# A change to a kernel

A Trainium2 kernel in raw Bass. Each change is traced through the code before it is run; then its result is given, and at the end why.

## The inputs

From the reference program:

~~~python
kernel_name = 'mk_dlrm_tower_d1_rec_r8_1f33e9'
~~~

The reference program's inputs, by name, type and shape:

~~~text
dense_ctx: float32 [512, 16]
ids: int32 [512, 32]
tbl_0: float32 [1250, 16]
tbl_1: float32 [1250, 16]
tbl_2: float32 [1250, 16]
tbl_3: float32 [125000, 16]
tbl_4: float32 [1000, 16]
tbl_5: float32 [125000, 16]
tbl_6: float32 [1000, 16]
tbl_7: float32 [1000, 16]
tbl_8: float32 [1250, 16]
tbl_9: float32 [1000, 16]
tbl_10: float32 [1000, 16]
tbl_11: float32 [125000, 16]
tbl_12: float32 [12500, 16]
tbl_13: float32 [125000, 16]
tbl_14: float32 [1000, 16]
tbl_15: float32 [1000, 16]
tbl_16: float32 [12500, 16]
tbl_17: float32 [1250, 16]
tbl_18: float32 [1250, 16]
tbl_19: float32 [1250, 16]
tbl_20: float32 [1000, 16]
tbl_21: float32 [12500, 16]
tbl_22: float32 [12500, 16]
tbl_23: float32 [1250, 16]
tbl_24: float32 [125000, 16]
tbl_25: float32 [12500, 16]
tbl_26: float32 [125000, 16]
tbl_27: float32 [1250, 16]
tbl_28: float32 [1250, 16]
tbl_29: float32 [12500, 16]
tbl_30: float32 [1250, 16]
tbl_31: float32 [1250, 16]
W_top1: float32 [208, 512]
b_top1: float32 [512]
W_top2: float32 [512, 256]
b_top2: float32 [256]
W_top3: float32 [256, 1]
L0_rec_W0: float32 [32, 32, 64]
L0_rec_W1: float32 [32, 64, 64]
L0_rec_W2: float32 [32, 64, 64]
~~~

## The kernel

This version passes the check below. Lines that stand in the diff are not repeated here, as marked.

~~~python
from contextlib import ExitStack
import concourse.bass as bass
from concourse import mybir
F32 = mybir.dt.float32
I32 = mybir.dt.int32
ALU = mybir.AluOpType
ACT = mybir.ActivationFunctionType
AX_X = mybir.AxisListType.X
P = 128
BATCH, FIELDS, DIM, HID = 512, 32, 16, 64
CHUNK = 32
N = CHUNK * DIM
PAIR = 2 * N
PAIRS = BATCH // (2 * CHUNK)
STREAMS = 2
MREP = 4
HROWS = P // MREP
TILES = FIELDS // MREP
HHALF = HID // HROWS
L0TILES = FIELDS // 2 // MREP
QCOLS = PAIR // MREP
# ... lines 22 to 38 stand in the diff
GRING = 4
# ... lines 40 to 51 stand in the diff
        t += nt
    return units
# ... lines 54 to 103 stand in the diff
        def ps(name, shape):
            return ctx.enter_context(nc.psum_tensor(name, shape, F32))
        def sem(name):
            return ctx.enter_context(nc.semaphore(name))
        fields_dram = [nc.dram_tensor(f"fields{p}", (2 * FIELDS, PAIR), F32).ap() for p in range(PAIRS)]
        ids_sb = sb("ids_sb", [P, PAIRS * GATHERS], I32)
# ... lines 110 to 154 stand in the diff
        relayed = [[sem(f"relayed{s}_{g}") for g in range(HHALF)] for s in range(STREAMS)]
# ... lines 156 to 168 stand in the diff
            sp.dma_start(ids_sb[:, :], ids).then_inc(ids_in, 16)
            sp.dma_start(first_sb[:, :], first_row).then_inc(ids_in, 16)
# ... lines 171 to 182 stand in the diff
            def scratch(pair):
                sp.wait_ge(rows_in[pair], 16 * GATHERS)
                for c in range(2):
                    copy = fields_dram[pair][c * FIELDS:(c + 1) * FIELDS, :]
                    sp.dma_start(copy.rearrange("m (q x) -> (m q) x", q=QUART),
# ... lines 188 to 223 stand in the diff
                    if t >= IN_FLIGHT:
                        sp.wait_ge(fields_in[s][t - IN_FLIGHT], landed)
# ... lines 226 to 236 stand in the diff
                for ab in range(2):
                    sp.dma_start(stack01[layer * HID:(layer + 1) * HID, ab * half_cols:(ab + 1) * half_cols],
                                 feats[layer][ab * HID:(ab + 1) * HID, :, :].rearrange("p c j -> p (c j)")) \
                      .then_inc(stack01_in, 16)
            sp.wait_ge(sums_done, len(ORDER))
            for ab in range(2):
                sp.dma_start(stack2[0:HID, ab * half_cols:(ab + 1) * half_cols],
                             feats[2][ab * HID:(ab + 1) * HID, :, :].rearrange("p c j -> p (c j)")) \
                  .then_inc(stack2_in, 16)
        @block.gpsimd
        def _(pool):
            def gather(i):
                pair, b = divmod(i, GATHERS)
                if b == 0 and pair >= GRING:
                    for c in range(2):
                        pool.wait_ge(scratch_in[pair % STREAMS][c], 16 * ((pair - GRING) // STREAMS + 1))
                nc.gpsimd.indirect_dma_start(
                    gathered[:, pair % GRING, b, :], None, table,
# ... lines 255 to 274 stand in the diff
                                        ALU.mult).then_inc(pz_ready, 1)
            pool.wait_ge(ids_in, 32)
            nc.gpsimd.tensor_tensor(index[:, :], ids_sb[:, :], first_sb[:, :].broadcast_to([P, PAIRS * GATHERS]),
                                    ALU.add).then_inc(index_ready, 1)
# ... lines 279 to 322 stand in the diff
                dve.wait_ge(relu_done, n + 1)
# ... lines 324 to 334 stand in the diff
        def _(act):
            def put_factors(n):
# ... lines 337 to 357 stand in the diff
                act.wait_ge(relu_done, n + 1)
                for g in range(HHALF):
                    for ab in range(2):
                        row = ab * HID + g * HROWS
# ... lines 362 to 380 stand in the diff
                nc.scalar.activation(top1[:, m, :], top1_bank(m),
                                     ACT.Relu, bias=bt1_sb[:, m:m + 1]).then_inc(top1_done, 1)
            for m in range(F_TOP2 // P):
                act.wait_ge(top2_ps, m + 1)
                nc.scalar.activation(top2[:, m, :], top2_bank(m), ACT.Relu,
                                     bias=bt2_sb[:, m:m + 1]).then_inc(top2_done, 1)
            act.wait_ge(y_ps, 1)
            nc.scalar.activation(y_sb, acc[0:1, 0, :], ACT.Copy).then_inc(y_done, 1)
            act.wait_ge(y_done, 1)
            for ab in range(2):
                act.dma_start(out.rearrange("(c a j) o -> o a c j", a=2, j=CHUNK)[:, ab, :, :],
                              y_sb[:, ab * (BATCH // 2):(ab + 1) * (BATCH // 2)]
                              .rearrange("o (c j) -> o c j", j=CHUNK)).then_inc(out_done, 16)
# ... lines 394 to 441 stand in the diff
                                 start=False, stop=True).then_inc(top1_ps, 1)
            for m in range(F_TOP2 // P):
                for j in range(F_TOP1 // P):
                    if m == 0:
                        pe.wait_ge(top1_done, j + 1)
                    last = nc.tensor.matmul(top2_bank(m), wt2_sb[:, j, m * P:(m + 1) * P],
                                            top1[:, j, :], start=j == 0, stop=j == F_TOP1 // P - 1)
                last.then_inc(top2_ps, 1)
            for m in range(F_TOP2 // P):
                pe.wait_ge(top2_done, m + 1)
                last = nc.tensor.matmul(acc[0:1, 0, :], wt3_sb[:, m:m + 1], top2[:, m, :],
                                        start=m == 0, stop=m == F_TOP2 // P - 1)
            last.then_inc(y_ps, 1)
def kernel(**inputs):
    import numpy as np
    import concourse.bacc as bacc
    from concourse.bass_utils import run_bass_kernel_spmd
    tables = [inputs[f"tbl_{f}"] for f in range(FIELDS)]
    first = np.cumsum([0] + [t.shape[0] for t in tables[:-1]])
    table = np.concatenate([np.asarray(t) for t in tables], axis=0)
    ids = np.asarray(inputs["ids"]).reshape(PAIRS, QUART, GATHERS, FIELDS).transpose(3, 1, 0, 2)
    ids = np.ascontiguousarray(ids.reshape(P, PAIRS * GATHERS))
    first_row = np.ascontiguousarray(np.repeat(first.astype(np.int32), QUART)[:, None])
    w0 = np.asarray(inputs["L0_rec_W0"])
    w0a = np.zeros((FIELDS, MREP, L0TILES, HID), w0.dtype)
    w0b = np.zeros((FIELDS, MREP, L0TILES, HID), w0.dtype)
    h = np.arange(FIELDS)
    for r in range(FIELDS // 2):
        w0a[:, r % MREP, r // MREP] = w0[h, (h + r) % FIELDS]
        if r:
            w0b[:, r % MREP, r // MREP] = w0[(h + r) % FIELDS, h]
# ... lines 473 to 478 stand in the diff
    def columns(v, tiles):
# ... lines 480 to 486 stand in the diff
        "wt1": np.asarray(inputs["W_top1"]), "bt1": columns(inputs["b_top1"], F_TOP1 // P),
        "wt2": np.asarray(inputs["W_top2"]), "bt2": columns(inputs["b_top2"], F_TOP2 // P),
        "wt3": columns(inputs["W_top3"], F_TOP2 // P),
        "dense": np.ascontiguousarray(dense.reshape(DIM, BATCH)),
    }
    nc = bacc.Bacc("TRN2", target_bir_lowering=False, num_devices=1)
    arrays = {f"in_{k}": np.ascontiguousarray(v) for k, v in arrays.items()}
    args = [nc.dram_tensor(k, v.shape, mybir.dt.from_np(v.dtype), kind="ExternalInput").ap()
            for k, v in arrays.items()]
    out = nc.dram_tensor("out_y", (BATCH, 1), F32, kind="ExternalOutput").ap()
    cin_dlrm(nc, *args, out)
    r = run_bass_kernel_spmd(nc, [arrays], core_ids=[0])
    return r.results[0]["out_y"]
~~~

## The check

Each version is built for the chip and then run in the instruction-level simulator with its race detector on. The run must end, and the outputs must be finite and agree with the reference within bounds. A version can fail by a data race, a semaphore race, a deadlock, NaN or inf, wrong values, a read of memory that it has not written, or a refusal by the build. The simulator fills memory that was never written with NaN and refuses most reads of bytes that still belong to an earlier tile. The race detector takes semaphore waits and drains, with what follows from them, as order. Queue order serves between TensorE's matmuls and transposes, except in the row-tile case below; on another engine it does not order a compute instruction's write after an earlier compute instruction's read, whatever the distance. It also counts as data races, when nothing orders them, two engines on one PSUM bank and 32-partition quadrant, reads included; two matmuls from different row tiles of one tiling mode into one bank and quadrant; and two Pool instructions in which different Q7 cores both read or both write the same 16 partitions, the cores being counted from each operand's start partition. A wait on an engine's compute instruction covers its earlier compute instructions. Most reads of SBUF or PSUM bytes last written under another tensor's name are refused, padding included.

## Change 1, to the kernel above

~~~diff
--- before.py
+++ after.py
@@ -22,17 +22,21 @@
 QUART = 4
 GATHERS = 2 * CHUNK // QUART
 F_TOP1, F_TOP2 = 512, 256
-ORDER = [(0, 0), (1, 0), (0, 1), (2, 0), (1, 1), (0, 2), (2, 1), (0, 3),
-         (1, 2), (1, 3), (2, 2), (0, 4), (2, 3), (0, 5), (1, 4), (1, 5),
-         (2, 4), (0, 6), (2, 5), (0, 7), (1, 6), (1, 7), (2, 6), (2, 7)]
+ORDER = [(0, 0), (0, 1), (1, 0), (1, 1), (2, 0),
+         (0, 2), (2, 1), (0, 3), (1, 2), (1, 3), (2, 2),
+         (0, 4), (2, 3), (0, 5), (1, 4), (1, 5), (2, 4),
+         (0, 6), (2, 5), (0, 7), (1, 6), (1, 7), (2, 6), (2, 7)]
 STEPS = range(len(ORDER))
-POOL_TILES = {(1, 0): 2, (2, 0): 2, (1, 1): 2, (2, 1): 3, (1, 2): 3, (1, 3): 3, (2, 2): 3, (2, 3): 3,
-              (1, 4): 3, (1, 5): 3, (2, 4): 3, (2, 5): 4, (1, 6): 5, (1, 7): 5, (2, 6): 5, (2, 7): 4}
+FIRST, SECOND = 0, 1
+SPREAD = (2, 3)
+SECOND_BEFORE = 5
+POOL_TILES = {(1, 0): 2, (1, 1): 3, (2, 0): 2, (2, 1): 3, (1, 2): 3, (1, 3): 3, (2, 2): 3,
+              (2, 3): 3, (1, 4): 3, (1, 5): 3, (2, 4): 3, (2, 5): 4, (1, 6): 5, (1, 7): 5, (2, 6): 5, (2, 7): 4}
 FIRST_GATHERS = 2 * GATHERS
-GATHERS_IN = {(0, 1): 10, (2, 0): 6, (1, 1): 8, (2, 1): 10, (0, 3): 2, (1, 2): 9, (1, 3): 9,
-              (2, 2): 9, (2, 3): 9, (1, 4): 8, (1, 5): 8, (2, 4): 8}
+GATHERS_IN = {(1, 0): 4, (1, 1): 8, (2, 0): 10, (0, 2): 2, (2, 1): 10, (0, 3): 2, (1, 2): 9, (1, 3): 9,
+              (2, 2): 9, (0, 4): 2, (2, 3): 8, (0, 5): 2, (1, 4): 7, (1, 5): 7, (2, 4): 7}
 SPLIT = {8: (4, 4), 7: (4, 3), 6: (3, 3), 5: (3, 2), 4: (4,), 3: (3,), 2: (2,)}
-VTILES, VRING = 4, 3
+VTILES = 10
 PRING = 4
 FRING = 3
 RRING = 3
@@ -40,12 +44,11 @@
 IN_FLIGHT = 3
 def vector_units(n):
     layer, pair = ORDER[n]
+    if n == FIRST:
+        return [(0, 0, 1), (0, 1, 1), (0, 2, 2), (0, L0TILES, 1)]
     if layer == 0:
-        return [(0, 0, 2), (0, 2, 2)] if pair == 0 else [(0, 0, L0TILES)]
-    if n == 1 or n == 3:
-        units = [(0, t, 2) for t in range(0, TILES, 2)]
-    else:
-        units = [(0, 0, 4), (0, 4, 4)]
+        return [(0, 0, L0TILES)]
+    units = [(0, t, 2) for t in range(0, TILES, 2)] if n in SPREAD else [(0, 0, 4), (0, 4, 4)]
     t = 0
     for nt in SPLIT[TILES - POOL_TILES[layer, pair]] if n < len(ORDER) - 1 else (2, 2):
         units.append((1, t, nt))
@@ -54,50 +57,87 @@
 def pool_units(n):
     layer, pair = ORDER[n]
     if layer == 0:
-        return [(0, L0TILES)]
+        return [] if n == FIRST else [(0, L0TILES)]
     return [(1, t) for t in range(TILES - POOL_TILES[layer, pair], TILES)]
-def tensor_order(n):
-    v, p = len(vector_units(n)), len(pool_units(n))
-    if ORDER[n][0] == 0:
-        return [("v", u) for u in range(v)] + [("p", 0)]
-    order, done = [], 0
-    for u in range(v):
-        while done * v < (u + 1) * p and (n > 1 or u == v - 1):
-            order.append(("p", done))
-            done += 1
-        order.append(("v", u))
-    return order
-def vectors_before(n):
-    return sum(len(vector_units(k)) for k in range(n))
-def pools_before(n):
-    return sum(len(pool_units(k)) for k in range(n))
-def products_before(n):
-    return sum(len(pool_units(k)) for k in range(n) if ORDER[k][0])
-def factors_before(n):
-    return sum(HHALF if ORDER[k][0] else 1 for k in range(n))
+def vector_program():
+    program = []
+    for n in [FIRST] + list(STEPS[2:]):
+        for u in range(len(vector_units(n))):
+            if n == 2 and u == SECOND_BEFORE:
+                program += [(SECOND, m) for m in range(len(vector_units(SECOND)))]
+            program.append((n, u))
+    return program
+def tensor_program():
+    program = []
+    for n in [FIRST] + list(STEPS[2:]):
+        v, p = len(vector_units(n)), len(pool_units(n))
+        if n in SPREAD:
+            program.append((n, "spread", 0))
+        done = 0
+        for u in range(v):
+            if n == 2 and u == SECOND_BEFORE:
+                program += [(SECOND, "v", m) for m in range(len(vector_units(SECOND)))] + [(SECOND, "p", 0)]
+            if ORDER[n][0]:
+                if n in SPREAD and u == 1:
+                    program.append((n, "spread", 1))
+                while done * v < u * p:
+                    program.append((n, "p", done))
+                    done += 1
+                if u == v - 1:
+                    program += [(n, "p", m) for m in range(done, p)]
+                    done = p
+            program.append((n, "v", u))
+        program += [(n, "p", m) for m in range(done, p)]
+    return program
+VECTOR = vector_program()
+TENSOR = tensor_program()
+POOLS = [(n, u) for n in [FIRST, 2, SECOND] + list(STEPS[3:]) for u in range(len(pool_units(n)))]
+assert VECTOR == [(n, u) for n, who, u in TENSOR if who == "v"]
+assert sorted(POOLS) == sorted((n, u) for n, who, u in TENSOR if who == "p")
+POOLS_USED = [(n, u) for n, who, u in TENSOR if who == "p"]
+def vectors_to(n):
+    return max(i for i, (m, _) in enumerate(VECTOR) if m == n) + 1
+def pools_to(n):
+    return max(i for i, (m, _) in enumerate(POOLS) if m == n) + 1
+def pools_used_to(n):
+    return max(i for i, (m, _) in enumerate(POOLS_USED) if m == n) + 1
 def step_of(layer, pair):
     return ORDER.index((layer, pair))
-FACTOR_USED = []
-for _n in STEPS:
-    for _g in range(HHALF if ORDER[_n][0] else 1):
-        _last = max(u for u, unit in enumerate(vector_units(_n)) if unit[0] == _g)
-        FACTOR_USED.append(vectors_before(_n) + _last + 1)
-PRODUCT_USED = []
-for _n in STEPS:
-    if ORDER[_n][0]:
-        PRODUCT_USED += [pools_before(_n) + _u + 1 for _u in range(len(pool_units(_n)))]
+def source(n):
+    layer, pair = ORDER[n]
+    return step_of(layer - 1, pair)
+FACTORS = list(dict.fromkeys((n, vector_units(n)[u][0]) for n, u in VECTOR))
+FACTOR_USED = [max(i for i, (n, u) in enumerate(VECTOR) if (n, vector_units(n)[u][0]) == entry) + 1
+               for entry in FACTORS]
+PUT = [entry for entry in FACTORS if entry[0] not in SPREAD]
+SPREADS = [(n, g) for n, who, g in TENSOR if who == "spread"]
+COPIED = [n for n in SPREAD if pool_units(n)]
+def places():
+    at, out = 0, []
+    for i, (n, u) in enumerate(VECTOR):
+        nt = vector_units(n)[u][2]
+        if at + nt > VTILES:
+            at = 0
+        over = [j for j, (first, tiles, _) in enumerate(out) if first < at + nt and at < first + tiles]
+        out.append((at, nt, over[-1] + 1 if over else 0))
+        at += nt
+    return out
+PLACES = places()
+PLANE = [entry for entry in POOLS if ORDER[entry[0]][0]]
+PRODUCT_USED = [POOLS_USED.index(entry) + 1 for entry in PLANE]
 def sum_places():
-    places, tiles = {}, 0
-    due = []
-    for n in STEPS:
-        for u, (_, _, nt) in enumerate(vector_units(n)):
-            tiles += nt
-            while due and tiles - due[0][1] >= 6:
-                places.setdefault((n, u), []).append(due.pop(0)[0])
-        due.append((n, tiles))
+    places, tiles, due = {}, 0, []
+    for i, (n, u) in enumerate(VECTOR):
+        tiles += vector_units(n)[u][2]
+        while due and tiles - due[0][1] >= 6:
+            places.setdefault(i, []).append(due.pop(0)[0])
+        if vectors_to(n) == i + 1:
+            due.append((n, tiles))
     return places, [n for n, _ in due]
 SUMS_AFTER, SUMS_LAST = sum_places()
-def cin_dlrm(nc, table, ids, first_row, w0a, w0b, w0c, w1, w2, wt1, bt1, wt2, bt2, wt3, dense, out):
+SUMS = [n for i in range(len(VECTOR)) for n in SUMS_AFTER.get(i, [])] + SUMS_LAST
+assert SUMS == list(STEPS), SUMS
+def cin_dlrm(nc, table, ids, first_row, unit, w0a, w0b, w0c, w1, w2, wt1, bt1, wt2, bt2, wt3, dense, out):
     with ExitStack() as ctx:
         def sb(name, shape, dt=F32):
             return ctx.enter_context(nc.sbuf_tensor(name, shape, dt))
@@ -110,45 +150,47 @@
         first_sb = sb("first_sb", [P, 1], I32)
         index = sb("index", [P, PAIRS * GATHERS], I32)
         gathered = sb("gathered", [P, GRING, GATHERS, DIM])
-        own = sb("own", [P, PAIR])
-        rotated = sb("rotated", [P, L0TILES, PAIR])
-        opposite = sb("opposite", [P, 2, QCOLS])
+        own = [sb(f"own{s}", [P, PAIR]) for s in range(STREAMS)]
+        rotated = [sb(f"rotated{s}", [P, L0TILES, PAIR]) for s in range(STREAMS)]
+        opposite = [sb(f"opposite{s}", [P, 2, QCOLS]) for s in range(STREAMS)]
         fields = [sb(f"fields_sb{s}", [P, TILES, PAIR]) for s in range(STREAMS)]
         hidden = [sb(f"hidden{s}", [P, HHALF, PAIR]) for s in range(STREAMS)]
         relu_out = [sb(f"relu_out{n}", [P, N]) for n in range(RRING)]
-        vz = sb("vz", [P, VRING, VTILES, PAIR])
+        vz = sb("vz", [P, VTILES, PAIR])
         pz = sb("pz", [P, PRING, PAIR])
         oz = sb("oz", [P, QCOLS])
+        unit_sb = sb("unit_sb", [P, P])
         w0a_sb = sb("w0a_sb", [P, L0TILES * HID])
         w0b_sb = sb("w0b_sb", [P, L0TILES * HID])
         w0c_sb = sb("w0c_sb", [P, MREP, HID])
         w_sb = [sb("w0_sb", [P, L0TILES, HID]),
                 sb("w1_sb", [P, HHALF * TILES, HID]), sb("w2_sb", [P, HHALF * TILES, HID])]
         feats = [sb(f"feats{layer}", [P, PAIRS, CHUNK]) for layer in range(3)]
-        stack01 = sb("stack01", [P, BATCH])
-        stack2 = sb("stack2", [P, BATCH])
-        wt1_sb = sb("wt1_sb", [P, F_TOP1])
-        wt1d_sb = sb("wt1d_sb", [P, F_TOP1])
-        wt2_sb = sb("wt2_sb", [P, F_TOP1 // P, F_TOP2])
         wt3_sb = sb("wt3_sb", [P, F_TOP2 // P])
         bt1_sb = sb("bt1_sb", [P, F_TOP1 // P])
         bt2_sb = sb("bt2_sb", [P, F_TOP2 // P])
-        top1 = vz[:, 0, 0:2, :].rearrange("p a (m n) -> p (a m) n", n=BATCH)
-        top2 = vz[:, 1, 0, :].rearrange("p (m n) -> p m n", n=BATCH)
-        y_sb = vz[0:1, 2, 0, 0:BATCH]
+        wt1_sb = rotated[0][:, 0, 0:F_TOP1]
+        wt1d_sb = rotated[0][:, 0, F_TOP1:2 * F_TOP1]
+        wt2_sb = rotated[0][:, 1, :].rearrange("p (m n) -> p m n", n=F_TOP2)
+        stack01 = rotated[0][:, 2, 0:BATCH]
+        stack2 = rotated[0][:, 2, BATCH:2 * BATCH]
+        top1 = vz[:, 0:2, :].rearrange("p a (m n) -> p (a m) n", n=BATCH)
+        top2 = vz[:, 2, :].rearrange("p (m n) -> p m n", n=BATCH)
+        y_sb = vz[0:1, 3, 0:BATCH]
         factor = [ps(f"factor{n}", [P, PAIR]) for n in range(FRING)]
         acc = ps("acc", [P, 2, N])
         ids_in = sem("ids_in")
         index_ready = sem("index_ready")
         rows_in = [sem(f"rows_in{p}") for p in range(PAIRS)]
         scratch_in = [[sem(f"scratch_in{s}_{c}") for c in range(2)] for s in range(STREAMS)]
-        own_in = sem("own_in")
-        rotated_in = [sem(f"rotated_in{t}") for t in range(L0TILES)]
-        opposite_in = sem("opposite_in")
+        own_in = [sem(f"own_in{s}") for s in range(STREAMS)]
+        rotated_in = [[sem(f"rotated_in{s}_{t}") for t in range(L0TILES)] for s in range(STREAMS)]
+        opposite_in = [sem(f"opposite_in{s}") for s in range(STREAMS)]
         fields_in = [[sem(f"fields_in{s}_{t}") for t in range(TILES)] for s in range(STREAMS)]
         w0_in, w0_ready, w1_in, w2_in = sem("w0_in"), sem("w0_ready"), sem("w1_in"), sem("w2_in")
+        unit_in = sem("unit_in")
         top_in, stack01_in, stack2_in = sem("top_in"), sem("stack01_in"), sem("stack2_in")
-        factor_ready = sem("factor_ready")
+        factor_put, factor_spread, hidden_copied = sem("factor_put"), sem("factor_spread"), sem("hidden_copied")
         vz_ready, vz_used = sem("vz_ready"), sem("vz_used")
         pz_ready, pz_used = sem("pz_ready"), sem("pz_used")
         relu_done, sums_done = sem("relu_done"), sem("sums_done")
@@ -156,13 +198,19 @@
         top1_ps, top1_done = sem("top1_ps"), sem("top1_done")
         top2_ps, top2_done = sem("top2_ps"), sem("top2_done")
         y_ps, y_done, out_done = sem("y_ps"), sem("y_done"), sem("out_done")
+        def factor_of(n, g):
+            return factor[FACTORS.index((n, g)) % FRING]
+        def factor_free(n, g):
+            e = FACTORS.index((n, g))
+            return FACTOR_USED[e - FRING] if e >= FRING else 0
         def top1_bank(m):
             return factor[m // 2][:, (m % 2) * N:(m % 2 + 1) * N]
         def top2_bank(m):
             return factor[2][:, m * N:(m + 1) * N]
         def relay_count(n):
-            layer, pair = ORDER[n]
-            return 32 * (2 * (pair // STREAMS) + layer)
+            _, pair = ORDER[n]
+            return 32 * sum(1 for m in STEPS[1:n + 1] if m not in SPREAD and ORDER[m][0]
+                            and ORDER[m][1] % STREAMS == pair % STREAMS)
         block = ctx.enter_context(nc.Block())
         @block.sync
         def _(sp):
@@ -171,12 +219,9 @@
             sp.dma_start(w0a_sb[:, :], w0a).then_inc(w0_in, 16)
             sp.dma_start(w0b_sb[:, :], w0b).then_inc(w0_in, 16)
             sp.dma_start(w0c_sb[:, :, :], w0c).then_inc(w0_in, 16)
+            sp.dma_start(unit_sb[:, :], unit).then_inc(unit_in, 16)
             sp.dma_start(w_sb[1][:, :, :], w1).then_inc(w1_in, 16)
             sp.dma_start(w_sb[2][:, :, :], w2).then_inc(w2_in, 16)
-            sp.dma_start(wt1_sb[:, :], wt1[0:2 * HID, :]).then_inc(top_in, 16)
-            sp.dma_start(wt1d_sb[0:HID + DIM, :], wt1[2 * HID:3 * HID + DIM, :]).then_inc(top_in, 16)
-            sp.dma_start(stack2[HID:HID + DIM, :], dense).then_inc(top_in, 16)
-            sp.dma_start(wt2_sb[:, :, :], wt2.rearrange("(m p) n -> p m n", p=P)).then_inc(top_in, 16)
             sp.dma_start(wt3_sb[:, :], wt3).then_inc(top_in, 16)
             sp.dma_start(bt1_sb[:, :], bt1).then_inc(top_in, 16)
             sp.dma_start(bt2_sb[:, :], bt2).then_inc(top_in, 16)
@@ -188,36 +233,35 @@
                                  gathered[:, pair % GRING, :, :].rearrange("p b d -> p (b d)")) \
                       .then_inc(scratch_in[pair % STREAMS][c], 16)
             def layer0_operands(pair):
-                span = fields_dram[pair]
+                span, s = fields_dram[pair], pair % STREAMS
                 landed = 16 * (pair // STREAMS + 1)
-                sp.wait_ge(scratch_in[pair % STREAMS][0], landed)
-                if pair:
-                    before = step_of(0, pair - 1)
-                    sp.wait_ge(vz_ready, vectors_before(before + 1))
-                    sp.wait_ge(factor_ready, factors_before(before + 1))
-                sp.dma_start(own[:, :],
-                             span[0:FIELDS, None, :].broadcast_to([FIELDS, MREP, PAIR])).then_inc(own_in, 16)
-                sp.wait_ge(scratch_in[pair % STREAMS][1], landed)
-                sent = [own_in]
+                sp.wait_ge(scratch_in[s][0], landed)
+                if pair >= STREAMS:
+                    before = step_of(0, pair - STREAMS)
+                    sp.wait_ge(vz_ready, vectors_to(before))
+                    sp.wait_ge(factor_put, PUT.index((before, 0)) + 1)
+                    if before != FIRST:
+                        sp.wait_ge(pz_ready, pools_to(before))
+                sp.dma_start(own[s][:, :],
+                             span[0:FIELDS, None, :].broadcast_to([FIELDS, MREP, PAIR])).then_inc(own_in[s], 16)
+                sp.wait_ge(scratch_in[s][1], landed)
+                both = bass.AP(span.tensor, span.offset, [[QCOLS, P], [FIELDS // 2 * PAIR, 2], [1, QCOLS]])
+                sp.dma_start(opposite[s][:, :, :], both).then_inc(opposite_in[s], 16)
+                sent = [own_in[s], opposite_in[s]]
                 for t in range(L0TILES):
                     turn = bass.AP(span.tensor, span.offset + MREP * t * PAIR,
                                    [[PAIR, FIELDS], [PAIR, MREP], [1, PAIR]])
                     if len(sent) >= IN_FLIGHT:
-                        sp.wait_ge(sent[-IN_FLIGHT], 16 * (pair + 1))
-                    sp.dma_start(rotated[:, t, :], turn).then_inc(rotated_in[t], 16)
-                    sent.append(rotated_in[t])
-                both = bass.AP(span.tensor, span.offset, [[QCOLS, P], [FIELDS // 2 * PAIR, 2], [1, QCOLS]])
-                sp.wait_ge(sent[-IN_FLIGHT], 16 * (pair + 1))
-                if pair:
-                    sp.wait_ge(pz_ready, pools_before(step_of(0, pair - 1) + 1))
-                sp.dma_start(opposite[:, :, :], both).then_inc(opposite_in, 16)
-            def field_tiles(pair, first, end):
+                        sp.wait_ge(sent[-IN_FLIGHT], landed)
+                    sp.dma_start(rotated[s][:, t, :], turn).then_inc(rotated_in[s][t], 16)
+                    sent.append(rotated_in[s][t])
+            def field_tiles(pair, first=0, end=TILES):
                 span, s = fields_dram[pair], pair % STREAMS
                 landed = 16 * (pair // STREAMS + 1)
                 if pair >= STREAMS and first == 0:
                     before = step_of(2, pair - STREAMS)
-                    sp.wait_ge(vz_ready, vectors_before(before + 1))
-                    sp.wait_ge(pz_ready, pools_before(before + 1))
+                    sp.wait_ge(vz_ready, vectors_to(before))
+                    sp.wait_ge(pz_ready, pools_to(before))
                 for t in range(first, end):
                     each = bass.AP(span.tensor, span.offset + MREP * t * PAIR,
                                    [[0, HROWS], [PAIR, MREP], [1, PAIR]])
@@ -226,11 +270,25 @@
                     sp.dma_start(fields[s][:, t, :], each).then_inc(fields_in[s][t], 16)
             scratch(0)
             layer0_operands(0)
-            field_tiles(0, 0, TILES)
-            for pair in range(1, PAIRS):
+            field_tiles(0, 0, 3)
+            scratch(1)
+            field_tiles(0, 3, 6)
+            layer0_operands(1)
+            field_tiles(0, 6)
+            field_tiles(1)
+            for pair in range(2, PAIRS, 2):
                 scratch(pair)
                 layer0_operands(pair)
-                field_tiles(pair, 0, TILES)
+                field_tiles(pair, 0, 4)
+                scratch(pair + 1)
+                layer0_operands(pair + 1)
+                field_tiles(pair, 4)
+                field_tiles(pair + 1)
+            sp.wait_ge(vz_ready, vectors_to(step_of(0, PAIRS - 2)))
+            sp.dma_start(wt1_sb, wt1[0:2 * HID, :]).then_inc(top_in, 16)
+            sp.dma_start(wt1d_sb[0:HID + DIM, :], wt1[2 * HID:3 * HID + DIM, :]).then_inc(top_in, 16)
+            sp.dma_start(stack2[HID:HID + DIM, :], dense).then_inc(top_in, 16)
+            sp.dma_start(wt2_sb, wt2.rearrange("(m p) n -> p m n", p=P)).then_inc(top_in, 16)
             half_cols = BATCH // 2
             for layer in range(2):
                 sp.wait_ge(sums_done, step_of(layer, PAIRS - 1) + 1)
@@ -255,20 +313,22 @@
                     bass.IndirectOffsetOnAxis(ap=index[:, i:i + 1], axis=0)).then_inc(rows_in[pair], 16)
             def opposite_product(n):
                 pair = ORDER[n][1]
-                pool.wait_ge(opposite_in, 16 * (pair + 1))
-                if pair:
-                    pool.wait_ge(pz_used, pools_before(step_of(0, pair - 1) + 1))
-                nc.gpsimd.tensor_tensor(oz[:, :], opposite[:, 0, :], opposite[:, 1, :],
-                                        ALU.mult).then_inc(pz_ready, 1)
+                pool.wait_ge(opposite_in[pair % STREAMS], 16 * (pair // STREAMS + 1))
+                if pair > 1:
+                    pool.wait_ge(pz_used, pools_used_to(step_of(0, pair - 1)))
+                nc.gpsimd.tensor_tensor(oz[:, :], opposite[pair % STREAMS][:, 0, :],
+                                        opposite[pair % STREAMS][:, 1, :], ALU.mult).then_inc(pz_ready, 1)
             def product(n, u):
                 layer, pair = ORDER[n]
                 s = pair % STREAMS
                 g, t = pool_units(n)[u]
                 if layer == 1:
                     pool.wait_ge(fields_in[s][t], 16 * (pair // STREAMS + 1))
-                if u == 0:
+                if u == 0 and n in SPREAD:
+                    pool.wait_ge(hidden_copied, COPIED.index(n) + 1)
+                elif u == 0:
                     pool.wait_ge(relayed[s][g], relay_count(n))
-                at = products_before(n) + u
+                at = PLANE.index((n, u))
                 if at >= PRING:
                     pool.wait_ge(pz_used, PRODUCT_USED[at - PRING])
                 nc.gpsimd.tensor_tensor(pz[:, at % PRING, :], fields[s][:, t, :], hidden[s][:, g, :],
@@ -279,44 +339,55 @@
             pool.wait_ge(index_ready, 1)
             for i in range(FIRST_GATHERS):
                 gather(i)
-            sent = FIRST_GATHERS
-            for n in STEPS:
-                more = GATHERS_IN.get(ORDER[n], 0)
+            sent, issued = FIRST_GATHERS, 0
+            for n, u in POOLS:
+                units, more = len(pool_units(n)), GATHERS_IN.get(ORDER[n], 0)
                 if ORDER[n][0] == 0:
                     for i in range(sent, sent + more):
                         gather(i)
                     opposite_product(n)
+                    sent += more
                 else:
-                    units = len(pool_units(n))
-                    for u in range(units):
-                        product(n, u)
-                        for i in range(sent + more * u // units, sent + more * (u + 1) // units):
-                            gather(i)
-                sent += more
-            assert sent == PAIRS * GATHERS
+                    issued = issued if u else 0
+                    product(n, u)
+                    for i in range(more * u // units, more * (u + 1) // units):
+                        gather(sent)
+                        sent += 1
+            assert sent == PAIRS * GATHERS, sent
         @block.vector
         def _(dve):
             dve.wait_ge(w0_in, 48)
             nc.vector.tensor_tensor(w_sb[0][:, :, :].rearrange("p t k -> p (t k)"), w0a_sb[:, :], w0b_sb[:, :],
                                     ALU.add).then_inc(w0_ready, 1)
-            def product(n, u):
+            def product(i):
+                n, u = VECTOR[i]
                 layer, pair = ORDER[n]
                 s = pair % STREAMS
+                landed = 16 * (pair // STREAMS + 1)
                 g, t, nt = vector_units(n)[u]
-                at = vectors_before(n) + u
-                entry = factors_before(n) + g
+                at, _, free = PLACES[i]
+                if free:
+                    dve.wait_ge(vz_used, free)
+                if layer == 0 and t == L0TILES:
+                    dve.wait_ge(opposite_in[s], landed)
+                    nc.vector.tensor_tensor(vz[:, at, 0:QCOLS], opposite[s][:, 0, :], opposite[s][:, 1, :],
+                                            ALU.mult).then_inc(vz_ready, 1)
+                    return
                 if u == 0 or vector_units(n)[u - 1][0] != g:
-                    dve.wait_ge(factor_ready, entry + 1)
+                    if n in SPREAD:
+                        dve.wait_ge(factor_spread, SPREADS.index((n, g)) + 1)
+                        if g == 1 and n in COPIED:
+                            dve.wait_ge(hidden_copied, COPIED.index(n) + 1)
+                    else:
+                        dve.wait_ge(factor_put, PUT.index((n, g)) + 1)
                 for tile in range(t, t + nt):
                     if layer == 0:
-                        dve.wait_ge(rotated_in[tile], 16 * (pair + 1))
+                        dve.wait_ge(rotated_in[s][tile], landed)
                     elif layer == 1 and g == 0:
-                        dve.wait_ge(fields_in[s][tile], 16 * (pair // STREAMS + 1))
-                if at >= VRING:
-                    dve.wait_ge(vz_used, at - VRING + 1)
-                src = fields[s] if layer else rotated
-                nc.vector.tensor_tensor(vz[:, at % VRING, 0:nt, :], src[:, t:t + nt, :],
-                                        factor[entry % FRING][:, None, :].broadcast_to([P, nt, PAIR]),
+                        dve.wait_ge(fields_in[s][tile], landed)
+                src = fields[s] if layer else rotated[s]
+                nc.vector.tensor_tensor(vz[:, at:at + nt, :], src[:, t:t + nt, :],
+                                        factor_of(n, g)[:, None, :].broadcast_to([P, nt, PAIR]),
                                         ALU.mult).then_inc(vz_ready, 1)
             def dim_sums(n):
                 layer, pair = ORDER[n]
@@ -324,11 +395,10 @@
                 nc.vector.tensor_reduce(feats[layer][:, pair, :],
                                         relu_out[n % RRING][:, :].rearrange("p (b d) -> p b d", d=DIM),
                                         op=ALU.add, axis=AX_X).then_inc(sums_done, 1)
-            for n in STEPS:
-                for u in range(len(vector_units(n))):
-                    product(n, u)
-                    for done in SUMS_AFTER.get((n, u), []):
-                        dim_sums(done)
+            for i in range(len(VECTOR)):
+                product(i)
+                for done in SUMS_AFTER.get(i, []):
+                    dim_sums(done)
             for done in SUMS_LAST:
                 dim_sums(done)
         @block.scalar
@@ -337,21 +407,35 @@
                 layer, pair = ORDER[n]
                 s = pair % STREAMS
                 for g in range(HHALF if layer else 1):
-                    entry = factors_before(n) + g
-                    if entry >= FRING:
-                        act.wait_ge(vz_ready, FACTOR_USED[entry - FRING])
+                    if factor_free(n, g):
+                        act.wait_ge(vz_ready, factor_free(n, g))
                     if layer == 0:
-                        act.wait_ge(own_in, 16 * (pair + 1))
-                        src = own[:, :]
+                        act.wait_ge(own_in[s], 16 * (pair // STREAMS + 1))
+                        src = own[s][:, :]
                     else:
                         act.wait_ge(relayed[s][g], relay_count(n))
                         src = hidden[s][:, g, :]
-                    nc.scalar.activation(factor[entry % FRING][:, :], src, ACT.Copy).then_inc(factor_ready, 1)
+                    nc.scalar.activation(factor_of(n, g)[:, :], src, ACT.Copy).then_inc(factor_put, 1)
+            def copy_hidden(n):
+                if n in COPIED:
+                    act.wait_ge(factor_spread, SPREADS.index((n, 1)) + 1)
+                    nc.scalar.activation(hidden[ORDER[n][1] % STREAMS][:, 1, :], factor_of(n, 1)[:, :],
+                                         ACT.Copy).then_inc(hidden_copied, 1)
             def relu(n):
-                act.wait_ge(vz_used, vectors_before(n + 1))
-                act.wait_ge(pz_used, pools_before(n + 1))
+                act.wait_ge(vz_used, vectors_to(n))
+                if pool_units(n):
+                    act.wait_ge(pz_used, pools_used_to(n))
                 if n >= RRING:
-                    act.wait_ge(sums_done, n - RRING + 1)
+                    before = n - RRING
+                    act.wait_ge(sums_done, before + 1)
+                    if ORDER[before][0] < 2:
+                        layer, pair = ORDER[before]
+                        after = step_of(layer + 1, pair)
+                        if after in SPREAD:
+                            act.wait_ge(factor_spread, SPREADS.index((after, 1)) + 1)
+                        else:
+                            for g in range(HHALF):
+                                act.wait_ge(relayed[pair % STREAMS][g], relay_count(after))
                 nc.scalar.activation(relu_out[n % RRING][:, :], acc[:, n % 2, :], ACT.Relu).then_inc(relu_done, 1)
             def relay(n):
                 s = ORDER[n][1] % STREAMS
@@ -362,19 +446,23 @@
                         act.dma_start(hidden[s][:, g, ab * N:(ab + 1) * N],
                                       relu_out[n % RRING][row:row + HROWS, None, :]
                                       .broadcast_to([HROWS, MREP, N])).then_inc(relayed[s][g], 16)
-            def source(n):
-                layer, pair = ORDER[n]
-                return step_of(layer - 1, pair) if layer else -1
-            put_factors(0)
-            for n in STEPS:
-                after = n + 1 if n + 1 < len(ORDER) else None
-                if after is not None and source(after) < n:
-                    put_factors(after)
+            put_factors(FIRST)
+            relu(FIRST)
+            copy_hidden(2)
+            put_factors(SECOND)
+            relu(SECOND)
+            relu(2)
+            relay(2)
+            copy_hidden(3)
+            put_factors(4)
+            relu(3)
+            relay(3)
+            for n in STEPS[4:]:
+                if n + 1 < len(ORDER):
+                    put_factors(n + 1)
                 relu(n)
                 if ORDER[n][0] < 2:
                     relay(n)
-                if after is not None and source(after) == n:
-                    put_factors(after)
             act.wait_ge(top_in, 112)
             for m in range(F_TOP1 // P):
                 act.wait_ge(top1_ps, m + 1)
@@ -394,48 +482,59 @@
             act.wait_ge(out_done, 32)
         @block.tensor
         def _(pe):
-            def contract(n):
+            def spread(n, g):
+                pe.wait_ge(relu_done, source(n) + 1)
+                if factor_free(n, g):
+                    pe.wait_ge(vz_ready, factor_free(n, g))
+                for ab in range(2):
+                    row = ab * HID + g * HROWS
+                    last = nc.tensor.matmul(factor_of(n, g)[:, ab * N:(ab + 1) * N], unit_sb[row:row + HROWS, :],
+                                            relu_out[source(n) % RRING][row:row + HROWS, :],
+                                            start=True, stop=True)
+                last.then_inc(factor_spread, 1)
+            def contract(n, who, u, start, stop):
                 layer, pair = ORDER[n]
-                if n >= 2:
+                if start and n >= 2:
                     pe.wait_ge(relu_done, n - 1)
-                order = tensor_order(n)
-                for at, (who, u) in enumerate(order):
-                    if who == "v":
-                        g, t, nt = vector_units(n)[u]
-                        unit = vectors_before(n) + u
-                        pe.wait_ge(vz_ready, unit + 1)
-                        pieces = [(g * TILES + t + j, vz[:, unit % VRING, j, :]) for j in range(nt)]
-                    else:
-                        g, t = pool_units(n)[u]
-                        pe.wait_ge(pz_ready, pools_before(n) + u + 1)
-                        if layer:
-                            pieces = [(g * TILES + t, pz[:, (products_before(n) + u) % PRING, :])]
-                        else:
-                            pieces = []
-                            for q in (0, 2, 1, 3):
-                                ab, cols = q // 2, slice(q % 2 * QCOLS, (q % 2 + 1) * QCOLS)
-                                last = nc.tensor.matmul(acc[ab * HID:(ab + 1) * HID, n % 2, cols],
-                                                        w0c_sb[:, q, :], oz[:, :],
-                                                        start=False, stop=q % 2 == 1)
-                    for j, (kt, z) in enumerate(pieces):
-                        start = at == 0 and j == 0
-                        stop = at == len(order) - 1 and j == len(pieces) - 1
-                        for ab in range(2):
-                            last = nc.tensor.matmul(acc[ab * HID:(ab + 1) * HID, n % 2, :],
-                                                    w_sb[layer][:, kt, :], z[:, ab * N:(ab + 1) * N],
-                                                    start=start, stop=stop)
-                    last.then_inc(vz_used if who == "v" else pz_used, 1)
+                if who == "v":
+                    g, t, nt = vector_units(n)[u]
+                    i = VECTOR.index((n, u))
+                    pe.wait_ge(vz_ready, i + 1)
+                    at = PLACES[i][0]
+                    pieces = [(g * TILES + t + j, vz[:, at + j, :]) for j in range(nt)]
+                    quarters = vz[:, at, 0:QCOLS]
+                else:
+                    g, t = pool_units(n)[u]
+                    pe.wait_ge(pz_ready, POOLS.index((n, u)) + 1)
+                    pieces = [(g * TILES + t, pz[:, PLANE.index((n, u)) % PRING, :])] if layer else []
+                    quarters = oz[:, :]
+                if layer == 0 and t == L0TILES:
+                    pieces = []
+                    for q in (0, 2, 1, 3):
+                        ab, cols = q // 2, slice(q % 2 * QCOLS, (q % 2 + 1) * QCOLS)
+                        last = nc.tensor.matmul(acc[ab * HID:(ab + 1) * HID, n % 2, cols], w0c_sb[:, q, :],
+                                                quarters, start=False, stop=q % 2 == 1)
+                for j, (kt, z) in enumerate(pieces):
+                    for ab in range(2):
+                        last = nc.tensor.matmul(acc[ab * HID:(ab + 1) * HID, n % 2, :],
+                                                w_sb[layer][:, kt, :], z[:, ab * N:(ab + 1) * N],
+                                                start=start and j == 0, stop=stop and j == len(pieces) - 1)
+                last.then_inc(vz_used if who == "v" else pz_used, 1)
             pe.wait_ge(w0_ready, 1)
-            contract(0)
             pe.wait_ge(w1_in, 16)
             pe.wait_ge(w2_in, 16)
-            for n in STEPS[1:]:
-                contract(n)
+            pe.wait_ge(unit_in, 16)
+            for at, (n, who, u) in enumerate(TENSOR):
+                if who == "spread":
+                    spread(n, u)
+                else:
+                    mine = [k for k, item in enumerate(TENSOR) if item[0] == n and item[1] != "spread"]
+                    contract(n, who, u, at == mine[0], at == mine[-1])
             pe.wait_ge(top_in, 112)
             pe.wait_ge(stack01_in, 64)
-            pe.wait_ge(vz_ready, vectors_before(len(ORDER)))
+            pe.wait_ge(vz_ready, len(VECTOR))
             for m in range(F_TOP1 // P):
-                nc.tensor.matmul(top1_bank(m), wt1_sb[:, m * P:(m + 1) * P], stack01[:, :], start=True, stop=False)
+                nc.tensor.matmul(top1_bank(m), wt1_sb[:, m * P:(m + 1) * P], stack01, start=True, stop=False)
             pe.wait_ge(stack2_in, 32)
             for m in range(F_TOP1 // P):
                 nc.tensor.matmul(top1_bank(m), wt1d_sb[0:HID + DIM, m * P:(m + 1) * P], stack2[0:HID + DIM, :],
@@ -473,6 +572,8 @@
     w0c = np.zeros((FIELDS, MREP, MREP, HID), w0.dtype)
     for i in range(MREP):
         w0c[:, i, i] = w0[h, (h + FIELDS // 2) % FIELDS]
+    unit = np.zeros((HHALF * 2, HROWS, HROWS, MREP), np.float32)
+    unit[:, np.arange(HROWS), np.arange(HROWS)] = 1
     def upper(w):
         w = np.asarray(w).reshape(TILES, MREP, HHALF, HROWS, HID).transpose(3, 1, 2, 0, 4)
         return np.ascontiguousarray(w.reshape(P, HHALF * TILES, HID))
@@ -480,7 +581,7 @@
         return np.ascontiguousarray(np.asarray(v).reshape(tiles, P).T)
     dense = np.asarray(inputs["dense_ctx"]).reshape(PAIRS, 2, CHUNK, DIM).transpose(3, 1, 0, 2)
     arrays = {
-        "table": table, "ids": ids, "first_row": first_row,
+        "table": table, "ids": ids, "first_row": first_row, "unit": unit.reshape(P, P),
         "w0a": w0a.reshape(P, -1), "w0b": w0b.reshape(P, -1),
         "w0c": w0c.reshape(P, MREP, HID),
         "w1": upper(inputs["L0_rec_W1"]), "w2": upper(inputs["L0_rec_W2"]),
~~~

### Trace

1. Hunks in order.
- Constants: new `ORDER`, `SPREAD = (2, 3)`, `SECOND_BEFORE`, `POOL_TILES`, `GATHERS_IN`; `VTILES = 10`, `VRING` gone.
- `vector_units`: step 0 gains the opposite unit; spread steps use pairs of tiles.
- Programs `VECTOR`, `TENSOR`, `POOLS`, `FACTORS`, `PUT`, `SPREADS`, `PLACES`, `PLANE`, with asserts.
- SBUF: `own`, `rotated`, `opposite` per stream; `vz` of 10 tiles; `unit_sb`; `wt1_sb`, `wt1d_sb`, `wt2_sb`, `stack01`, `stack2` become views of `rotated[0]`; new semaphores.
- `factor_of`, `factor_free`, `relay_count`.
- Sync: `unit` load; top loads moved late; operand waits; pair order.
- Pool: `opposite_product`, `product`, gather schedule.
- Vector: `product(i)`.
- Scalar: `put_factors`, `copy_hidden`, `relu`, prologue.
- Tensor: `spread`, `contract`.
- Host: `unit`.

2. SBUF per partition in bytes. `fields` 65536, `vz` 40960, `rotated` 32768, `hidden` 16384, `pz` 16384, `own` 8192, `w1_sb`+`w2_sb` 8192, `relu_out` 6144, `opposite` 4096, `w0a/b/c`+`w0_sb` 4096, `feats` 3072, `gathered` 4·16·16·4 = 4096, `oz` 1024, `unit_sb` 512, `ids_sb`+`index` 1024, small ones 36. The total is 212516 against about 208 KiB (about 212,800), so it fits by about 300 bytes before any padding. PSUM is unchanged: three `factor` tiles of two banks, `acc` two banks.

3. Build asserts. `GATHERS_IN` sums to 4+8+10+2+10+2+9+9+9+2+8+2+7+7+7 = 96, plus 32 gives 128 = 8·16. Steps 0 to 6 are (0,0), (0,1), (1,0), (1,1), (2,0), (0,2), (2,1). Step 2 has 4 units with g=0 and (3,3) with g=1; step 3 has 4 and (3,2). `VECTOR`: indices 0–3 step 0, 4–8 step 2 u0–4, 9 step 1, 10 step 2 u5, 11–16 step 3, 17–20 step 4. Step 1 finishes before step 2, so `SUMS` starts 0, 1, 2 as asserted.

4. Factor ring. `FACTORS` = (0,0), (2,0), (2,1), (1,0), (3,0), (3,1), (4,0), (4,1), on slots 0,1,2,0,1,2,0,1. `FACTOR_USED` = 4, 8, 11, 10, 15, 17. `put_factors(SECOND)` waits `vz_ready` 4; `spread(3,0)` waits 8; `spread(3,1)` waits 11; `put_factors(4)` waits 10 and 15. Each wait covers the last VectorE reader of that slot.

5. `TENSOR` order. Step 2 has v=6, p=2: spread0, v0, spread1, v1, p0 (0 < 1·2 holds at u=1, so p0 comes before v1), v1, v2, v3, p1 at u=4 (6 < 8), v4, then (1,v0), (1,p0), v5. Correction: the order is spread0, v0, spread1, p0, v1. `POOLS` begins (2,0), (2,1), (1,0), matching the use order.

6. Row tiles inside `spread`. With `row = ab * HID + g * HROWS`, the operands start at partitions 0 and 64 for g=0, and 32 and 96 for g=1, each with K = 32. Do two row tiles write one bank? The output is `factor_of(n, g)[:, ab * N:(ab + 1) * N]`, with N = 512 fp32, one bank per `ab`, so the two matmuls of one call hit different banks. Across calls, slot 1 receives (2,0) then (3,0) with the same rows per bank, and slot 2 likewise for g=1. Partition 96 is a listed tile start in the Trainium skill, "TensorE: Matmul & The Clock Gate".

7. Two readers on one bank. `copy_hidden(2)` reads slot 2 on ScalarE, and VectorE reads it for g=1. The line `if g == 1 and n in COPIED: dve.wait_ge(hidden_copied, ...)` puts VectorE after the copy. `spread(3,1)` rewrites slot 2 after `vz_ready` 11, which follows that wait, so the ScalarE read is covered. `copy_hidden(3)` is covered in the same way before (5,0) takes slot 2.

8. `copy_hidden(3)` writes `hidden[1][:, 1]`, which is first written there, and `copy_hidden(2)` does the same for `hidden[0]`. `relay(2)` overwrites `hidden[0][:, 1]` after `relu_done` 3; `relu(2)` waited `pz_used` 2, after the Pool reads of (2,0) and (2,1). `relay(3)` is closed likewise by `pz_used` 6.

9. `relay_count`. Stream 0 relays come at steps 2, 5 and onward; steps 0 and 1 are not relayed. `relay_count(4)` counts step 4 alone: 32, met by `relay(2)` with two DMAs per g. `relay_count(6)` = 32 from `relay(3)`. Step 8, (1,2), gives 64 from `relay(5)`. Can `relay(5)` be in flight while 32 is awaited? `put_factors(4)` waits 32 on ScalarE before it; Pool's wait at (4,0) precedes `pz_used` for step 4 and thus `relu(4)`. Does `relay(5)` overwrite `hidden[0]` under step 4's readers? `relu(4)` precedes it and waited on step 4's `pz_used`.

10. Scalar prologue, for cycles. `relu(0)` needs `vz_used` 4; `spread(2,0)` needs `relu_done` 1. `copy_hidden(2)` needs `factor_spread` 2, which follows v0 of step 2. `put_factors(1)` needs `own_in[1]`, after `scratch(1)`, whose gathers are among the first 32. `relu(1)` needs `vz_used` 10 and `pz_used` 3. `relu(2)` needs `vz_used` 11; `spread(3,0)` needs `relu_done` 2. Step 3's start waits `relu_done` 2, step 4's waits 3. `copy_hidden(3)` needs spread(3,1), which needs `vz_ready` 11 and v0 of step 3. `put_factors(4)` needs `vz_ready` 15, the g=0 units of step 3. `relu(3)` waits `sums_done` 1 and `factor_spread` 2. No cycle forms.

11. `acc` banks. Step 1 (bank 1) starts after step 0, with nothing earlier in bank 1. Step 2 (bank 0) waits `relu_done` 1. `relu(1)` reads bank 1 while step 2 writes bank 0, which are separate banks.

12. Sync against gathers. `layer0_operands(3)` comes before `field_tiles(2, 4)`. It waits `factor_put` for (1,0) and step 1's products, all early. `scratch(3)` needs 64 gathers: Pool order gives 32+4+0+8+10+2+10 = 66 by step 6, none needing pair 2's fields. `opposite_product(5)` needs pair 2 (48 rows): 56 sent. Step 7 needs 64: 68 sent. For pair 4, 80 are needed: 68+9+9+9 = 95 by step 10, and gathers from 64 on wait on `scratch_in` counts of pair 0. `scratch(5)` needs 96: 97 at step 11, issued before `opposite_product(11)`. Pair 7 needs 128 before `field_tiles(6, 4)`: reached in step 16.

13. `scratch_in` waits. Gather 96 (pair 6) waits 32 on `scratch_in[0][c]`, pair 2. `scratch(4)` raises it to 48 after sync's own wait for 32. A wait for 32 issued later sees ordered increments.

14. `oz`. `if pair > 1` drops the wait for pair 1, which is the first writer, since step 0 uses `vz`. Pair 2 waits `pz_used` 3. `opposite[s]` is rewritten after `vz_ready` 4 for pair 2 and `pz_ready` otherwise.

15. Top weights in `rotated[0]`. Sync waits `vectors_to(step_of(0, 6))`, the last read of `rotated[0]`, which also follows the `rotated_in[0]` waits. `top_in` totals 7·16 = 112. The views share one tensor name, and every byte read is written by a top or stack load. `top1` in `vz[:, 0:2]` is written after `top1_ps`, which covers earlier matmul reads.

16. `PLACES`: `over[-1] + 1` waits for the latest overlapping unit's `vz_used`, covering earlier ones. The opposite unit writes and reads only `0:QCOLS`. `unit[i, j, j, :] = 1` yields column 4j+m from row j, matching the relay layout.

17. No fault was found on the printed lines. The riskiest access is the shared slot-2 bank, closed by the `hidden_copied` wait. Residual risks are the SBUF margin of about 300 bytes and a semaphore race. The version is forecast to pass.

Verdict before the run: it passes the check (chance of passing: 62 in 100).

### Result

The version passed the check.

## Why change 1 passed

A near version failed with a data race:

~~~text
RaceCondition: Single-core race (core 0)
READ(fields0) without proper synchronization with prior op WRITE(fields0) that updates scratch_in0_1 to 16, but this READ only waited on scratch_in0_1 >= 0. Both are SDMA packets (numbered per (queue, engine) ring, over the whole run, in the order their producers registered them): prior is packets on HWDGE queue of SP (qSPDynamicHW) engines 0,1,2,3,4,5,6,7,8,9,10,11,12,13,14,15 (#12 on engine 0); current is packets on HWDGE queue of SP (qSPDynamicHW) engines 0,1,2,3,4,5,6,7,8,9,10,11,12,13,14,15 (#14 on engine 0): the two DMAs spray these bytes over their engines differently (or the simulator  [cut]
[cut]
~~~

From that version to this one:

~~~diff
--- before.py
+++ after.py
@@ -245,7 +245,7 @@
                 sp.dma_start(own[s][:, :],
                              span[0:FIELDS, None, :].broadcast_to([FIELDS, MREP, PAIR])).then_inc(own_in[s], 16)
+                sp.wait_ge(scratch_in[s][1], landed)
                 both = bass.AP(span.tensor, span.offset, [[QCOLS, P], [FIELDS // 2 * PAIR, 2], [1, QCOLS]])
                 sp.dma_start(opposite[s][:, :, :], both).then_inc(opposite_in[s], 16)
-                sp.wait_ge(scratch_in[s][1], landed)
                 sent = [own_in[s], opposite_in[s]]
                 for t in range(L0TILES):
~~~

The most fragile place is the load of `opposite[s]`, which this change moves ahead of the `rotated` loads in `layer0_operands`. `scratch` writes two copies into `fields_dram[pair]`: rows 0–31 signal `scratch_in[s][0]`, and rows 32–63 signal `scratch_in[s][1]`. The pattern `both` spans `P * QCOLS` = 32768 elements, or 32 rows, and reads them again from `FIELDS // 2 * PAIR`. That second read covers rows 16–47 and so reaches into the second copy. `sp.wait_ge(scratch_in[s][1], landed)` stands just before this DMA and orders it. In the earlier kernel the DMA came last, behind the same wait.

The near version puts the wait one DMA later. Its message shows a READ of `fields0` that "only waited on scratch_in0_1 >= 0", against the WRITE that raises it to 16. The message does not name the destination; the reader is the `both` DMA, the only one that lost the wait. It is issued two DMAs after the second copy, with the `own` load between, which matches #12 and #14 in the message.

The rule comes from the Trainium skill, "DMA: Bandwidth & Descriptors": a DMA that reads what an earlier DMA wrote must wait for that DMA's completion semaphore, because sharing a queue does not order them. The message agrees. On a chip the near version could load stale rows (not run).

The trace in hindsight. The pass was forecast without checking the access that the near version breaks. No step traces the DRAM rows that `both` reads, or the `scratch_in[s][1]` wait as what orders that read; for `opposite[s]`, step 14 covers only the rewrite in SBUF. Steps 4, 7, 10 and 12 carried the forecast by closing the factor ring, the shared bank and the wait cycles. Steps 5 and 12 hold slips that do not change the forecast. Step 5 first lists v1 before p0 and corrects itself. Step 12 says that gathers from 64 on wait on counts of pair 0, but only gather 64 does; gathers 80, 96 and 112 wait on pairs 1, 2 and 3. Step 2 rested on an approximate 208 KiB limit with padding ignored; its total of 212516 bytes recounts. The result settles both doubts of step 17 for this check: the build found space, and no semaphore race was reported.

To carry over. When a change moves a DMA that reads a DRAM scratch tensor written by several DMAs, work out which rows its access pattern reaches. Then check that the wait on each writer's semaphore still precedes it, since a shared queue does not order them.
